# A change to a kernel

A Trainium2 kernel in raw Bass for eight cores. Each change is traced through the code before it is run; then its result is given, and at the end why.

## The inputs

From the reference program:

~~~python
kernel_name = 'mk_hybrid_d1_jaxref_1024_02ed6e'
~~~

The reference program's inputs, by name, type and shape, before any split over the cores:

~~~text
L0_attn_a_x: float32 [16, 2048, 1024]
L0_attn_a_Wq: float32 [1024, 1024]
L0_attn_a_bq: float32 [1024]
L0_attn_a_Wk: float32 [1024, 1024]
L0_attn_a_bk: float32 [1024]
L0_attn_a_Wv: float32 [1024, 1024]
L0_attn_a_bv: float32 [1024]
L0_attn_a_Wo: float32 [1024, 1024]
L0_attn_b_Wq: float32 [1024, 1024]
L0_attn_b_Wk: float32 [1024, 1024]
L0_attn_b_Wv: float32 [1024, 1024]
L0_attn_b_Wo: float32 [1024, 1024]
L0_attn_b_bo: float32 [1024]
L0_ffn_Wp1: float32 [1024, 128]
L0_ffn_bp1: float32 [128]
L0_ffn_Wp2: float32 [128, 8]
L0_ffn_bp2: float32 [8]
L0_ffn_W1: float32 [8, 1024, 2048]
L0_ffn_b1: float32 [8, 2048]
L0_ffn_W2: float32 [8, 2048, 1024]
L0_ffn_b2: float32 [8, 1024]
L0_ffn_Wo: float32 [1024, 1024]
L0_ffn_bo: float32 [1024]
~~~

## The kernel

This version passes the check below. Parts that the changes do not touch are left out, as marked.

~~~python
import numpy as np
from contextlib import ExitStack
import concourse.bass as bass
import concourse.mybir as mybir
from concourse.bass_utils import run_bass_kernel_spmd
from concourse.bass_core_rust import IndirectOffsetOnAxis
F32 = mybir.dt.float32
BF16 = mybir.dt.bfloat16
I32 = mybir.dt.int32
ALU = mybir.AluOpType
AX = mybir.AxisListType
AF = mybir.ActivationFunctionType
B, S, D = 16, 2048, 1024
H, HD = 16, 64
NSEQ = 2
NT = S // 128
NG = S // 512
NCH = D // 128
FF = 2048
NFC = FF // 128
NEXP, NAV = 8, 128
INV_SCALE_A = 1.0 / 32.0
SCALE_B = float(64 ** -0.25)
EPS_LN = 1e-5
EPS_B = 1e-6
TWO_PI_HI = float(np.float32(2 * np.pi))
TWO_PI_LO = float(2 * np.pi - np.float64(np.float32(2 * np.pi)))
KB = 1024
SEMS = (
# ... lines 30 to 44 left out
    "pmm",
    "pt1",
    "rope",
    "vmm",
    "vev",
    "qmm",
    "qev",
# ... lines 52 to 93 left out
class Table:
    def __init__(self):
        self.at = {}
        self.n = {}
        self.known = False
    def again(self):
        self.n = {}
        self.known = True
    def N(self, sem, key=None, by=1):
        self.n[sem] = self.n.get(sem, 0) + by
        if key is not None:
            self.at[sem, key] = self.n[sem]
        return by
    def V(self, sem, key):
        return self.at[sem, key] if self.known else self.at.get((sem, key), 1)
    def last(self, sem):
        return self.n[sem]
def emit(nc, T):
    N, V, last = T.N, T.V, T.last
    es = ExitStack()
    xin = nc.dram_tensor("xin", [NSEQ, S, D], F32, kind="ExternalInput")
    yout = nc.dram_tensor("yout", [NSEQ, S, D], F32, kind="ExternalOutput")
    xs = nc.dram_tensor("xs", [NSEQ, S, D], F32, kind="Internal")
    dr = {}
    for name, shape in [
        ("aWqT", [D, D]), ("aWkT", [D, D]), ("aWvT", [D, D]), ("aWoT", [D, D]),
        ("abq_fm", [128, NCH]), ("abk_fm", [128, NCH]), ("abv", [1, D]),
# ... lines 121 to 126 left out
    ]:
        dr[name] = nc.dram_tensor(name, shape, F32, kind="ExternalInput")
    sm = {name: es.enter_context(nc.semaphore(name)) for name in SEMS}
    place = [16512]
    def sb(name, shape, dt=F32):
        n = 4 if dt in (F32, I32) else 2
        for k in shape[1:]:
            n *= k
        t = nc.alloc_sbuf_tensor_at(name, shape, dt, offset=place[0])
        place[0] += (n + 31) // 32 * 32
        assert place[0] <= nc.sbuf_usable_end, name
        return t
    ident = sb("ident", [128, 128], BF16)
    psw = sb("psw", [128, 128], BF16)
    ones_b = sb("ones_b", [128, 64], BF16)
    one1 = sb("one1", [128, 1])
    mask2 = sb("mask2", [128, 2], BF16)
    rev8 = sb("rev8", [128, NEXP])
    grid = sb("grid", [128, NFC])
# ... lines 146 to 148 left out
    mv = sb("mv", [128, 8, 2])
    rn = sb("rn", [128, 8, 2])
    area = place[0]
    w_k, w_v, w_q, w_o = (sb(nm, [128, NCH, D], BF16) for nm in ("a_wk", "a_wv", "a_wq", "a_wo"))
    k_sb = sb("k_sb", [128, NCH, S], BF16)
    v_sb = sb("v_sb", [128, NT, D], BF16)
    ring5 = [sb(f"ring5_{i}", [128, NCH, 512], BF16) for i in range(5)]
    cos_t = sb("cos_t", [128, S], BF16)
    sin_t = sb("sin_t", [128, S], BF16)
    e_sb = sb("e_sb", [128, 4, 1024], BF16)
    pv_u = sb("pv_u", [128, 512])
    pv_s = sb("pv_s", [128, 512])
    raw = sb("raw", [128, 2, 512], BF16)
    rt1 = sb("rt1", [128, 2, 512], BF16)
    rt2 = sb("rt2", [128, 2, 512], BF16)
    a_xt = sb("a_xt", [128, 2, D])
    a_xn = sb("a_xn", [128, 1, D], BF16)
    bv_bc = sb("bv_bc", [128, D], BF16)
    bq_c = sb("bq_c", [128, NCH])
    bk_c = sb("bk_c", [128, NCH])
    place[0] = area + 64 * KB
    pos = sb("t_pos", [128, 512])
    ang = sb("t_ang", [128, 512])
    tq = sb("t_tq", [128, 512])
    tqi = sb("t_tqi", [128, 512], I32)
    tg1 = sb("t_g1", [128, 512])
    tsh = sb("t_sh", [128, 512])
    tcb = sb("t_cb", [128, 512])
    frow = sb("t_frow", [1, 128])
    fcol = sb("t_fcol", [128, 1])
    place[0] = area
    w1s = [sb(f"w1s{i}", [128, NCH, FF], BF16) for i in range(2)]
    w2s = sb("w2s", [128, NFC, D], BF16)
    wof = sb("wof", [128, NCH, D], BF16)
# ... lines 183 to 210 left out
    place[0] = area
# ... lines 212 to 230 left out
    wide = [es.enter_context(nc.psum_tensor(f"wide{i}", [128, 2, 512], F32)) for i in range(2)]
    bank = [es.enter_context(nc.psum_tensor(f"bank{i}", [128, 512], F32)) for i in range(4, 8)]
    half = [wide[0][:, 0, :], wide[0][:, 1, :], wide[1][:, 0, :], wide[1][:, 1, :]] + [b[:] for b in bank]
# ... lines 234 to 241 left out
    PH = ("a", "f", "b", "f")
    def all_of(e, n):
        if n >= 0:
            e.wait_ge(sm["res"], V("res", (n, "end")))
    def pool_init(g):
        g.memset(ident[:], 0.0).then_inc(sm["const"], N("const"))
        g.memset(psw[:], 0.0).then_inc(sm["const"], N("const"))
        g.memset(mask2[:], 1.0).then_inc(sm["const"], N("const"))
        g.wait_ge(sm["const"], last("const"))
        g.affine_select(out=ident[:], in_=ident[:], compare_op=ALU.not_equal,
                        fill=1.0, base=0, pattern=[[-1, 128]], channel_multiplier=1)
        p3 = psw[:].rearrange("p (i two) -> p i two", two=2)
        g.affine_select(out=p3[:, :, 0], in_=p3[:, :, 0], compare_op=ALU.not_equal,
                        fill=-1.0, base=-1, pattern=[[-2, 64]], channel_multiplier=1)
        g.affine_select(out=p3[:, :, 1], in_=p3[:, :, 1], compare_op=ALU.not_equal,
                        fill=1.0, base=0, pattern=[[-2, 64]], channel_multiplier=1)
        g.affine_select(out=mask2[:, 0:1], in_=mask2[:, 0:1], compare_op=ALU.is_ge,
                        fill=0.0, base=63, pattern=[[0, 1]], channel_multiplier=-1)
        g.memset(ones_b[:], 1.0)
        g.memset(one1[:], 1.0)
        g.memset(mhalf[:], -0.5)
        g.memset(lnk[:], float(-np.log(SCALE_B)))
        g.iota(pos[:], pattern=[[1, 512]], base=0, channel_multiplier=0, allow_small_or_imprecise_dtypes=True)
        g.iota(rev8[:], pattern=[[-1, NEXP]], base=NEXP, channel_multiplier=0,
               allow_small_or_imprecise_dtypes=True)
        g.iota(grid[:], pattern=[[128, NFC]], base=0, channel_multiplier=1,
               allow_small_or_imprecise_dtypes=True)
        f3 = frow[:].rearrange("p (h i two) -> p h i two", h=2, two=2)
        for i in range(32):
            ins = g.memset(f3[:, :, i, :], float(np.float32(10000.0 ** (-i / 32.0))))
        ins.then_inc(sm["const"], N("const", "all"))
    def pool_rstd(g, n, k):
        g.wait_ge(sm["lns"], V("lns", (n, k)))
        g.tensor_scalar(rn[:, k % 8, 0:1], mv[:, k % 8, 1:2], EPS_LN, None, ALU.add).then_inc(sm["lnr"], N("lnr"))
        g.wait_ge(sm["lnr"], last("lnr"))
        g.tensor_tensor(rn[:, k % 8, 0:1], rn[:, k % 8, 0:1], mhalf[:, 0:1], ALU.pow).then_inc(sm["lnr"], N("lnr"))
        g.wait_ge(sm["lnr"], last("lnr"))
        g.tensor_scalar(rn[:, k % 8, 1:2], mv[:, k % 8, 0:1], rn[:, k % 8, 0:1], -1.0, ALU.mult, ALU.mult
                        ).then_inc(sm["lnr"], N("lnr", (n, k)))
    def load_w(g, n, nm, dst, src):
        for hf in range(2):
            g.dma_start(dst[:, hf * 4:hf * 4 + 4, :],
                        src.rearrange("(c p) j -> p c j", p=128)[:, hf * 4:hf * 4 + 4, :]
                        ).then_inc(sm[f"{nm}{hf}"], N(f"{nm}{hf}", n, 16))
    def pool_attn_a(g, n):
        load_w(g, n, "wk", w_k, dr["aWkT"])
        load_w(g, n, "wv", w_v, dr["aWvT"])
        g.dma_start(bv_bc[:], dr["abv"][0:1, :].partition_broadcast(128)).then_inc(sm["bv"], N("bv", n, 16))
        load_w(g, n, "wq", w_q, dr["aWqT"])
        load_w(g, n, "wo", w_o, dr["aWoT"])
        for s in range(NSEQ):
            k0 = s * 2 * NT
            for tt in range(4):
                pool_rstd(g, n, k0 + tt)
            for g_ in range(NG):
                for c in range(NCH):
                    pool_cos(g, "kev", (s, "k", g_, c), c, g_)
                if g_ + 1 < NG:
                    for tl in range(4):
                        pool_rstd(g, n, k0 + (g_ + 1) * 4 + tl)
            for c in range(NCH):
                pool_cos(g, "kev", (s, "q", 0, c), c, 0)
            for g_ in range(1, NG):
                for c in range(NCH):
                    pool_cos(g, "qev", (s, "q", g_, c), c, g_)
    def pool_cos(g, sem, key, c, g_):
        g.wait_ge(sm[sem], V(sem, key))
        prev = before_chunk(key, 2)
        if prev:
            g.wait_ge(sm["rope"], V("rope", prev))
        g.tensor_tensor(rt1[:, c % 2, :], raw[:, c % 2, :], cos_t[:, g_ * 512:(g_ + 1) * 512], ALU.mult
                        ).then_inc(sm["pt1"], N("pt1", key))
    CHUNKS = [(s, k, g_, c) for s in range(NSEQ) for k, g_ in
              [("k", 0), ("k", 1), ("k", 2), ("k", 3), ("q", 0), ("q", 1), ("q", 2), ("q", 3)]
              for c in range(NCH)]
    def before_chunk(key, by):
        i = CHUNKS.index(key) - by
        return CHUNKS[i] if i >= 0 else None
# ... lines 320 to 397 left out
    def load_x(sy, n, k, xt, nslot, s, t):
        sy.dma_start(xt[:, k % nslot, :], rows(dsrc(n, s), t)
                     ).then_inc(sm[f"ld{k % nslot}"], N(f"ld{k % nslot}", (n, k), 16))
    def store_x(sy, n, k, xt, nslot, s, t):
        i = stores[0] % 4
        if stores[0] >= 4:
            sy.wait_ge(sm[f"sd{i}"], last(f"sd{i}"))
        T.at["slot", (n, k)] = i
        sy.dma_start(rows(ddst(n, s), t), xt[:, k % nslot, :]
                     ).then_inc(sm[f"sd{i}"], N(f"sd{i}", (n, k), 16))
        stores[0] += 1
    def stored(sy, n, k):
        i = T.at["slot", (n, k)]
        sy.wait_ge(sm[f"sd{i}"], V(f"sd{i}", (n, k)))
# ... lines 412 to 414 left out
    def sp_attn_a(sy, n):
        sy.dma_start(bq_c[:], dr["abq_fm"][:]).then_inc(sm["bq"], N("bq", n, 16))
        sy.dma_start(bk_c[:], dr["abk_fm"][:]).then_inc(sm["bk"], N("bk", n, 16))
        for s in range(NSEQ):
            k0 = s * 2 * NT
# ... lines 420 to 423 left out
                elif s > 0:
                    stored(sy, n, k - 2)
                load_x(sy, n, k, a_xt, 2, s, t)
            for t in range(NT):
                k = k0 + NT + t
                if t < 2:
                    sy.wait_ge(sm["lna"], V("lna", (n, k - 2)))
                else:
                    sy.wait_ge(sm["res"], V("res", (n, s, t - 2, 1)))
                    store_x(sy, n, k - 2, a_xt, 2, s, t - 2)
                    stored(sy, n, k - 2)
                load_x(sy, n, k, a_xt, 2, s, t)
            for t in range(NT - 2, NT):
                sy.wait_ge(sm["res"], V("res", (n, s, t, 1)))
                store_x(sy, n, k0 + NT + t, a_xt, 2, s, t)
    def sp_ffn(sy, n):
        all_of(sy, n - 1)
        all_stored(sy)
        for s in range(NSEQ):
            sy.dma_start(xl[:, s, :], dsrc(n, s)[S - 1:S, :].rearrange("o (c p) -> p (o c)", p=128),
                         allow_slow_non_contiguous=True).then_inc(sm["xl"], N("xl", (n, s), 16))
        sy.dma_start(wp1[:], dr["fWp1"].rearrange("(c p) f -> p c f", p=128)).then_inc(sm["rl0"], N("rl0", n, 16))
        sy.dma_start(bp1[:], dr["fbp1"][:]).then_inc(sm["rl1"], N("rl1", n, 16))
        sy.dma_start(wp2[:], dr["fWp2"][:]).then_inc(sm["rl2"], N("rl2", n, 16))
        sy.dma_start(bp2[:], dr["fbp2"][0:1, :].partition_broadcast(128)).then_inc(sm["rl3"], N("rl3", n, 16))
        sy.dma_start(bo_bc[:], dr["fbo"][0:1, :].partition_broadcast(128)).then_inc(sm["bo3"], N("bo3", n, 16))
# ... lines 450 to 481 left out
    def slot_x(s, g_):
        return ring5[(3 * s + g_) % 5]
    def slot_q(s, g_):
        return ring5[(3 * s + 4 + g_) % 5]
    def pe_a_flip(t, n, s, tt):
        k = s * 2 * NT + tt
        t.wait_ge(sm["lna"], V("lna", (n, k)))
        if tt > 1:
            t.wait_ge(sm["tra"], V("tra", (n, s, tt - 2)))
        pe_flip(t, a_xn[:, 0, :], 6 + tt % 2, "tr", (n, s, tt))
    def pe_chunk(t, n, s, kind, g_, c, w, wname):
        key = (s, kind, g_, c)
        prev = before_chunk(key, 2)
        if prev and prev[1:3] in (("k", 0), ("k", 1), ("k", 2), ("k", 3), ("q", 0)):
            t.wait_ge(sm["kev"], V("kev", prev))
        for cc in range(NCH):
            if c == 0 and cc % 4 == 0:
                t.wait_ge(sm[f"{wname}{cc // 4}"], V(f"{wname}{cc // 4}", n))
            ins = t.matmul(half[c % 2], w[:, cc, c * 128:(c + 1) * 128], slot_x(s, g_)[:, cc, :],
                           start=(cc == 0), stop=(cc == NCH - 1))
        ins.then_inc(sm["kmm"], N("kmm", key))
    def pe_swap(t, s, kind, g_, c):
        key = (s, kind, g_, c)
        t.wait_ge(sm["kev"], V("kev", key))
        prev = before_chunk(key, 2)
        if prev and prev[1:3] in (("k", 0), ("k", 1), ("k", 2), ("k", 3), ("q", 0)):
            t.wait_ge(sm["rope"], V("rope", (prev, "t2")))
        t.matmul(half[2 + c % 2], psw[:], raw[:, c % 2, :], start=True, stop=True
                 ).then_inc(sm["pmm"], N("pmm", key))
    def pe_attn_a(t, n, s):
        for tt in range(4):
            pe_a_flip(t, n, s, tt)
        for g_ in range(NG):
            t.wait_ge(sm["tra"], V("tra", (n, s, g_ * 4 + 3)))
            for c in range(NCH):
                pe_chunk(t, n, s, "k", g_, c, w_k, "wk")
                if c > 0:
                    pe_swap(t, s, "k", g_, c - 1)
            for u in range(8):
                tl, hf = u // 2, u % 2
                i = g_ * 8 + u
                if i > 1:
                    t.wait_ge(sm["vev"], V("vev", (s, i - 2)))
                for cc in range(NCH):
                    if u < 2 and g_ == 0 and cc % 4 == 0:
                        t.wait_ge(sm[f"wv{cc // 4}"], V(f"wv{cc // 4}", n))
                    ins = t.matmul(half[4 + u % 2], slot_x(s, g_)[:, cc, tl * 128:(tl + 1) * 128],
                                   w_v[:, cc, hf * 512:(hf + 1) * 512], start=(cc == 0), stop=(cc == NCH - 1))
                ins.then_inc(sm["vmm"], N("vmm", (s, i)))
                if u == 0:
                    pe_swap(t, s, "k", g_, NCH - 1)
                if g_ + 1 < NG and u in (4, 5, 6, 7):
                    pe_a_flip(t, n, s, (g_ + 1) * 4 + u - 4)
        for c in range(NCH):
            pe_chunk(t, n, s, "q", 0, c, w_q, "wq")
            if c > 0:
                pe_swap(t, s, "q", 0, c - 1)
        pe_swap(t, s, "q", 0, NCH - 1)
        t.wait_ge(sm["vev"], V("vev", (s, NG * 8 - 1)))
        t.wait_ge(sm["rope"], V("rope", (s, "q", 0, NCH - 1)))
        def place_of(i):
            return i // 128, i // 16 % 8, i % 16
        def scores(i):
            qg, hp, kc = place_of(i)
            if kc == 0 and qg > 0:
                t.wait_ge(sm["rope"], V("rope", (s, "q", qg, hp)))
            for hh in range(2):
                r = slice(hh * 64, hh * 64 + 64)
                ins = t.matmul(wide[i % 2][:, hh, :], k_sb[r, hp, kc * 128:(kc + 1) * 128],
                               slot_q(s, qg)[r, hp, :], start=True, stop=True)
            ins.then_inc(sm["st"], N("st", (s, i)))
        def values(i):
            qg, hp, kc = place_of(i)
            if kc == 0 and i > 0:
                t.wait_ge(sm["nev"], V("nev", (s, i // 16 - 1)))
            fl = dict(start=(kc == 0), stop=(kc == NT - 1), skip_group_check=True)
            for hh in range(2):
                r = slice(hh * 64, hh * 64 + 64)
                h0 = (2 * hp + hh) * 64
                t.matmul(half[4][r, :], v_sb[:, kc, h0:h0 + 64], e_sb[:, i % 4, hh * 512:(hh + 1) * 512],
                         tile_position=(0, hh * 64), **fl)
            for hh in range(2):
                r = slice(hh * 64, hh * 64 + 64)
                ins = t.matmul(half[5][r, :], ones_b[:], e_sb[:, i % 4, hh * 512:(hh + 1) * 512],
                               tile_position=(0, hh * 64), **fl)
            ins.then_inc(sm["pv"], N("pv", (s, i)))
        def out_mm(qg, u, cc, bk):
            tl, hf = u // 2, u % 2
            return t.matmul(half[bk], slot_q(s, qg)[:, cc, tl * 128:(tl + 1) * 128],
                            w_o[:, cc, hf * 512:(hf + 1) * 512], start=(cc == 0), stop=(cc == NCH - 1))
        def between(i):
            qg, r, kc = place_of(i)
            if kc < 8 and qg + 1 < NG:
                if kc == 0 and not (qg == 0 and r == 0):
                    t.wait_ge(sm["rope"], V("rope", (before_chunk((s, "q", qg + 1, r), 1), "t2")))
                ins = t.matmul(half[6], w_q[:, kc, r * 128:(r + 1) * 128], slot_x(s, qg + 1)[:, kc, :],
                               start=(kc == 0), stop=(kc == NCH - 1))
# ... lines 579 to 600 left out
        for i in range(n_st):
            t.wait_ge(sm["ex"], V("ex", (s, i)))
            if i + 2 < n_st:
                scores(i + 2)
            between(i)
            if i > 0:
                values(i - 1)
        values(n_st - 1)
        t.wait_ge(sm["nrm"], V("nrm", (s, NG * NCH - 1)))
        for u in range(8):
            if u > 0:
# ... lines 612 to 680 left out
    def pe_attn_b(t, n):
        all_of(t, n - 1)
        nj = NSEQ * NT
        C = [wide[1][:, 0, :].rearrange("p (c e) -> p c e", c=4), wide[1][:, 1, :].rearrange("p (c e) -> p c e", c=4)]
# ... lines 685 to 775 left out
                    ins.then_inc(sm["om"], N("om", (n, p, hf)))
    def pe_program(t):
        t.wait_ge(sm["const"], V("const", "all"))
        t.matmul(half[0][:, 0:1], frow[:], one1[0:1, :], start=True, stop=True).then_inc(sm["frq"], N("frq"))
        t.wait_ge(sm["tab"], V("tab", "fcol"))
        for s in range(NSEQ):
            pe_attn_a(t, 0, s)
        pe_ffn(t, 1)
        pe_attn_b(t, 2)
        pe_ffn(t, 3)
    def dve_init(v):
        def step(ins, key=None):
            ins.then_inc(sm["tab"], N("tab", key))
            v.wait_ge(sm["tab"], last("tab"))
        v.wait_ge(sm["const"], V("const", "all"))
        v.wait_ge(sm["frq"], last("frq") if T.known else 1)
        step(v.tensor_copy(fcol[:], half[0][:, 0:1]), "fcol")
        for b in range(NG):
            sl = slice(b * 512, (b + 1) * 512)
            step(v.tensor_scalar(ang[:], pos[:], float(b * 512), fcol[:], ALU.add, ALU.mult))
            step(v.tensor_scalar(tq[:], ang[:], float(1.0 / (2 * np.pi)), 0.5, ALU.mult, ALU.add))
            step(v.tensor_copy(tqi[:], tq[:]))
            step(v.tensor_copy(tq[:], tqi[:]))
            step(v.scalar_tensor_tensor(tcb[:], tq[:], -TWO_PI_HI, ang[:], ALU.mult, ALU.add))
            for lim, cmp, fix in ((np.pi, ALU.is_gt, ALU.add), (-np.pi, ALU.is_lt, ALU.subtract)):
                step(v.tensor_single_scalar(tg1[:], tcb[:], float(lim), cmp))
                step(v.tensor_tensor(tq[:], tq[:], tg1[:], fix))
            step(v.scalar_tensor_tensor(ang[:], tq[:], -TWO_PI_HI, ang[:], ALU.mult, ALU.add))
            step(v.tensor_scalar_mul(tq[:], tq[:], -TWO_PI_LO))
            step(v.tensor_add(ang[:], ang[:], tq[:]))
            v.tensor_scalar(ang[:], ang[:], float(np.pi), float(-np.pi), ALU.min, ALU.max
                            ).then_inc(sm["tab"], N("tab", (b, "ang")))
            v.wait_ge(sm["sin"], V("sin", (b, 1)))
            step(v.tensor_mul(tcb[:], tsh[:], tsh[:]))
            step(v.tensor_scalar(cos_t[:, sl], tcb[:], -2.0, 1.0, ALU.mult, ALU.add), (b, "end"))
    def dve_stats(v, n, k, xt, nslot):
        x = xt[:, k % nslot, :]
        v.wait_ge(sm[f"ld{k % nslot}"], V(f"ld{k % nslot}", (n, k)))
        for h2 in range(2):
            ins = v.bn_stats(st6[:, k % 8, h2, :], x[:, h2 * 512:(h2 + 1) * 512])
        ins.then_inc(sm["lns"], N("lns"))
        v.wait_ge(sm["lns"], last("lns"))
        v.bn_aggr(mv[:, k % 8, :], st6[:, k % 8, :, :]).then_inc(sm["lns"], N("lns", (n, k)))
    def dve_rotate(v, key, psem, bk, dst):
        s, kind, g_, c = key
        v.wait_ge(sm[psem], V(psem, key))
        v.tensor_tensor(rt2[:, c % 2, :], half[bk], sin_t[:, g_ * 512:(g_ + 1) * 512], ALU.mult
                        ).then_inc(sm["rope"], N("rope", (key, "t2")))
        v.wait_ge(sm["rope"], last("rope"))
        v.wait_ge(sm["pt1"], V("pt1", key))
        v.tensor_tensor(dst, rt1[:, c % 2, :], rt2[:, c % 2, :], ALU.add).then_inc(sm["rope"], N("rope", key))
    def dve_attn_a(v, n, s):
        k0 = s * 2 * NT
        for tt in range(4):
            dve_stats(v, n, k0 + tt, a_xt, 2)
        for g_ in range(NG):
            sl = slice(g_ * 512, (g_ + 1) * 512)
            for c in range(NCH):
                dve_rotate(v, (s, "k", g_, c), "pmm", 2 + c % 2, k_sb[:, c, sl])
            for u in range(8):
                i = g_ * 8 + u
                if u % 2 == 0 and g_ + 1 < NG:
                    dve_stats(v, n, k0 + (g_ + 1) * 4 + u // 2, a_xt, 2)
                v.wait_ge(sm["vmm"], V("vmm", (s, i)))
                if i == 0 and s == 0:
                    v.wait_ge(sm["bv"], V("bv", n))
                hf = u % 2
                v.tensor_tensor(v_sb[:, g_ * 4 + u // 2, hf * 512:(hf + 1) * 512], half[4 + hf],
                                bv_bc[:, hf * 512:(hf + 1) * 512], ALU.add).then_inc(sm["vev"], N("vev", (s, i)))
        for c in range(NCH):
            dve_rotate(v, (s, "q", 0, c), "pmm", 2 + c % 2, slot_q(s, 0)[:, c, :])
        def evict(i):
            v.wait_ge(sm["pv"], V("pv", (s, i * 16 + 15)))
            if i > 0:
                v.wait_ge(sm["nrm"], V("nrm", (s, i - 1)))
            v.tensor_copy(pv_s[:], half[5])
            v.tensor_copy(pv_u[:], half[4]).then_inc(sm["nev"], N("nev", (s, i)))
        def normalize(i):
            v.wait_ge(sm["nev"], last("nev"))
            v.reciprocal(pv_s[:], pv_s[:]).then_inc(sm["nrm"], N("nrm"))
            v.wait_ge(sm["nrm"], last("nrm"))
            v.tensor_tensor(slot_q(s, i // 8)[:, i % 8, :], pv_u[:], pv_s[:], ALU.mult
                            ).then_inc(sm["nrm"], N("nrm", (s, i)))
        def residual(u, bk):
            tt, hf = u // 2, u % 2
            k = k0 + NT + tt
            if hf == 0:
                v.wait_ge(sm[f"ld{k % 2}"], V(f"ld{k % 2}", (n, k)))
            v.wait_ge(sm["om"], V("om", (n, s, tt, hf)))
            x = a_xt[:, k % 2, hf * 512:(hf + 1) * 512]
            v.tensor_tensor(x, x, half[bk], ALU.add).then_inc(sm["res"], N("res", (n, s, tt, hf)))
        for i in range(NG * NCH + 1):
            qg, r = i // 8, i % 8
# ... lines 869 to 887 left out
        def step(ins, key=None):
            ins.then_inc(sm["rdv"], N("rdv", key))
            v.wait_ge(sm["rdv"], last("rdv"))
# ... lines 891 to 921 left out
    def dve_ffn(v, n):
        def flip_out(k):
            v.wait_ge(sm["tr"], V("tr", (n, k)))
            v.tensor_copy(f_xnT[k // 4 % 2][:, :, k % 4 * 128:(k % 4 + 1) * 128], flip(6 + k % 2)
                          ).then_inc(sm["trd"], N("trd", (n, k)))
        for k in range(4):
            dve_stats(v, n, k, f_xt, 8)
        dve_router(v, n)
        for k in range(4):
            flip_out(k)
        for G in range(2 * NG):
            for tl in range(4):
                k = G * 4 + tl
                if G + 1 < 2 * NG:
                    dve_stats(v, n, k + 4, f_xt, 8)
                v.wait_ge(sm["lnr"], V("lnr", (n, k)))
                v.tensor_scalar_add(r1[:, tl:tl + 1], rn[:, k % 8, 0:1], 1.0).then_inc(sm["prep"], N("prep"))
                v.wait_ge(sm["prep"], last("prep"))
                v.wait_ge(sm["lna"], V("lna", (n, k)))
                v.tensor_scalar(f_xt[:, k % 8, :], f_xt[:, k % 8, :], r1[:, tl:tl + 1], rn[:, k % 8, 1:2],
                                ALU.mult, ALU.add).then_inc(sm["prep"], N("prep", (n, k)))
            if G + 1 < 2 * NG:
                for tl in range(4):
                    flip_out((G + 1) * 4 + tl)
            for u in range(8):
                k, hf = G * 4 + u // 2, u % 2
                x = f_xt[:, k % 8, hf * 512:(hf + 1) * 512]
                v.wait_ge(sm["padd"], V("padd", (n, k)))
                v.wait_ge(sm["om"], V("om", (n, k, hf)))
                v.scalar_tensor_tensor(x, half[4 + hf], 0.3, x, ALU.mult, ALU.add
                                       ).then_inc(sm["res"], N("res", (n, k, hf)))
        T.at["res", (n, "end")] = last("res")
    def dve_attn_b(v, n):
# ... lines 955 to 959 left out
        def residual(j):
            v.wait_ge(sm["padd"], V("padd", (n, j)))
            for hf in range(2):
                x = b_xt[:, j % 6, hf * 512:(hf + 1) * 512]
                v.wait_ge(sm["om"], V("om", (n, j, hf)))
                v.tensor_tensor(x, x, half[6 + hf], ALU.add).then_inc(sm["res"], N("res", (n, j, hf)))
        for j in range(2):
            dve_stats(v, n, j, b_xt, 6)
        for j in range(nj + 2):
# ... lines 969 to 987 left out
            if j < nj:
# ... lines 989 to 1000 left out
                v.reduce_sum(sm16[:], eq[:, j % 2, :].rearrange("p (h d) -> p h d", h=H), axis=AX.X
                             ).then_inc(sm["qsm"], N("qsm"))
                v.wait_ge(sm["qsm"], last("qsm"))
                v.reciprocal(sm16[:], sm16[:]).then_inc(sm["qsm"], N("qsm", (n, j, "rec")))
                v.wait_ge(sm["kex"], V("kex", (n, j)))
# ... lines 1006 to 1010 left out
                    dve_stats(v, n, j + 2, b_xt, 6)
        T.at["res", (n, "end")] = last("res")
    def dve_program(v):
        dve_init(v)
        for s in range(NSEQ):
            dve_attn_a(v, 0, s)
        dve_ffn(v, 1)
        dve_attn_b(v, 2)
        dve_ffn(v, 3)
    def act_init(a):
        for b in range(NG):
            a.wait_ge(sm["tab"], V("tab", (b, "ang")))
            if b > 0:
                a.wait_ge(sm["tab"], V("tab", (b - 1, "end")))
            a.activation(tsh[:], ang[:], AF.Sin, scale=0.5).then_inc(sm["sin"], N("sin", (b, 0)))
            a.activation(sin_t[:, b * 512:(b + 1) * 512], ang[:], AF.Sin).then_inc(sm["sin"], N("sin", (b, 1)))
    def act_ln(a, n, k, xt, nslot, xn, nxn):
        a.wait_ge(sm["lnr"], V("lnr", (n, k)))
        a.activation(xn[:, k % nxn, :], xt[:, k % nslot, :], AF.Identity,
                     bias=rn[:, k % 8, 1:2], scale=rn[:, k % 8, 0:1]).then_inc(sm["lna"], N("lna", (n, k)))
    def act_attn_a(a, n, s):
        k0 = s * 2 * NT
        def tile(tt):
            if tt > 0:
                a.wait_ge(sm["tr"], V("tr", (n, s, tt - 1)))
            act_ln(a, n, k0 + tt, a_xt, 2, a_xn, 1)
        def flip_out(tt):
            a.wait_ge(sm["tr"], V("tr", (n, s, tt)))
            a.copy(slot_x(s, tt // 4)[:, :, tt % 4 * 128:(tt % 4 + 1) * 128], flip(6 + tt % 2)
                   ).then_inc(sm["tra"], N("tra", (n, s, tt)))
        def chunk(kind, g_, c, bias):
            key = (s, kind, g_, c)
            a.wait_ge(sm["kmm"], V("kmm", key))
            prev = before_chunk(key, 2)
            if prev:
                psem = "pmm" if prev[1] == "k" or prev[2] == 0 else "qpm"
                a.wait_ge(sm[psem], V(psem, prev))
                a.wait_ge(sm["pt1"], V("pt1", prev))
            a.activation(raw[:, c % 2, :], half[c % 2], AF.Identity, bias=bias[:, c:c + 1]
                         ).then_inc(sm["kev"], N("kev", key))
        for tt in range(4):
            tile(tt)
            flip_out(tt)
        a.wait_ge(sm["bk"], V("bk", n))
        a.wait_ge(sm["bq"], V("bq", n))
        for g_ in range(NG):
            for c in range(NCH):
                chunk("k", g_, c, bk_c)
            if g_ + 1 < NG:
                for tl in range(4):
                    tile((g_ + 1) * 4 + tl)
                    flip_out((g_ + 1) * 4 + tl)
        for c in range(NCH):
            chunk("q", 0, c, bq_c)
        for i in range(NG * NCH * NT):
            a.wait_ge(sm["st"], V("st", (s, i)))
            if i >= 4:
                a.wait_ge(sm["pv"], V("pv", (s, i - 4)))
            elif s > 0:
                a.wait_ge(sm["pv"], V("pv", (s - 1, NG * NCH * NT - 4 + i)))
            a.activation(e_sb[:, i % 4, :], wide[i % 2][:].rearrange("p a b -> p (a b)"), AF.Exp, scale=INV_SCALE_A
                         ).then_inc(sm["ex"], N("ex", (s, i)))
    def act_ffn(a, n):
        def tile(k):
            if k > 1:
                a.wait_ge(sm["tr"], V("tr", (n, k - 2)))
            act_ln(a, n, k, f_xt, 8, f_xn, 2)
# ... lines 1078 to 1106 left out
    def act_attn_b(a, n):
        nj = NSEQ * NT
        att8 = half[4].rearrange("p (c t) -> p c t", c=NCH)
        def tile(j):
            if j > 1:
                a.wait_ge(sm["tr"], V("tr", (n, j - 2)))
            act_ln(a, n, j, b_xt, 6, b_xn, 2)
        def flip_out(j):
            a.wait_ge(sm["tr"], V("tr", (n, j)))
            if j > 1:
                a.wait_ge(sm["bv_"], V("bv_", (n, j - 2, 1)))
            a.copy(b_xnT[:, j % 2, :, :], flip(5)).then_inc(sm["tra"], N("tra", (n, j)))
# ... lines 1119 to 1141 left out
        for j in range(nj + 1):
# ... lines 1143 to 1146 left out
            if j < nj:
# ... lines 1148 to 1158 left out
                for hf in range(2):
                    a.wait_ge(sm["bv_"], V("bv_", (n, j, hf)))
                    a.copy(vb[:, j % 2, hf * 512:(hf + 1) * 512], half[hf]).then_inc(sm["vcp"], N("vcp", (n, j, hf)))
            if p >= 0:
                attention_out(p, 1)
# ... lines 1164 to 1167 left out
            if j + 2 < nj:
                tile(j + 2)
    def act_program(a):
        act_init(a)
        for s in range(NSEQ):
            act_attn_a(a, 0, s)
        act_ffn(a, 1)
        act_attn_b(a, 2)
        act_ffn(a, 3)
# ... lines 1177 to 1228 left out
    for core in range(ncores):
# ... lines 1230 to 1232 left out
~~~

## The check

Each version is built for the chip and then run in the instruction-level simulator with its race detector on. The run must end, and the outputs must be finite and agree with the reference within bounds. A version can fail by a data race, a semaphore race, a deadlock, NaN or inf, wrong values, a read of memory that it has not written, or a refusal by the build. The simulator fills memory that was never written with NaN and refuses most reads of bytes that still belong to an earlier tile.

## Change 1, to the kernel above

~~~diff
--- before.py
+++ after.py
@@ -45,6 +45,8 @@
     "pmm",
     "pt1",
     "rope",
+    "ones",
+    "wks", "wr0", "wr1",
     "vmm",
     "vev",
     "qmm",
@@ -114,6 +116,7 @@
     xin = nc.dram_tensor("xin", [NSEQ, S, D], F32, kind="ExternalInput")
     yout = nc.dram_tensor("yout", [NSEQ, S, D], F32, kind="ExternalOutput")
     xs = nc.dram_tensor("xs", [NSEQ, S, D], F32, kind="Internal")
+    wks = nc.dram_tensor("wks", [128, NCH, D], BF16, kind="Internal")
     dr = {}
     for name, shape in [
         ("aWqT", [D, D]), ("aWkT", [D, D]), ("aWvT", [D, D]), ("aWoT", [D, D]),
@@ -138,7 +141,6 @@
         return t
     ident = sb("ident", [128, 128], BF16)
     psw = sb("psw", [128, 128], BF16)
-    ones_b = sb("ones_b", [128, 64], BF16)
     one1 = sb("one1", [128, 1])
     mask2 = sb("mask2", [128, 2], BF16)
     rev8 = sb("rev8", [128, NEXP])
@@ -149,24 +151,28 @@
     mv = sb("mv", [128, 8, 2])
     rn = sb("rn", [128, 8, 2])
     area = place[0]
-    w_k, w_v, w_q, w_o = (sb(nm, [128, NCH, D], BF16) for nm in ("a_wk", "a_wv", "a_wq", "a_wo"))
+    w_v, w_q, w_o = (sb(nm, [128, NCH, D], BF16) for nm in ("a_wv", "a_wq", "a_wo"))
     k_sb = sb("k_sb", [128, NCH, S], BF16)
-    v_sb = sb("v_sb", [128, NT, D], BF16)
+    v_at = place[0]
+    w_k = sb("a_wk", [128, NCH, D], BF16)
+    place[0] = v_at
+    v_sb = sb("v_sb", [128, NT, NCH, 192], BF16)
     ring5 = [sb(f"ring5_{i}", [128, NCH, 512], BF16) for i in range(5)]
     cos_t = sb("cos_t", [128, S], BF16)
     sin_t = sb("sin_t", [128, S], BF16)
     e_sb = sb("e_sb", [128, 4, 1024], BF16)
-    pv_u = sb("pv_u", [128, 512])
+    pv_x = sb("pv_x", [128, 2, 512])
+    bv_bc = sb("bv_bc", [128, D], BF16)
+    place[0] -= 2 * KB
     pv_s = sb("pv_s", [128, 512])
     raw = sb("raw", [128, 2, 512], BF16)
     rt1 = sb("rt1", [128, 2, 512], BF16)
     rt2 = sb("rt2", [128, 2, 512], BF16)
     a_xt = sb("a_xt", [128, 2, D])
     a_xn = sb("a_xn", [128, 1, D], BF16)
-    bv_bc = sb("bv_bc", [128, D], BF16)
     bq_c = sb("bq_c", [128, NCH])
     bk_c = sb("bk_c", [128, NCH])
-    place[0] = area + 64 * KB
+    place[0] = area + 48 * KB
     pos = sb("t_pos", [128, 512])
     ang = sb("t_ang", [128, 512])
     tq = sb("t_tq", [128, 512])
@@ -174,8 +180,11 @@
     tg1 = sb("t_g1", [128, 512])
     tsh = sb("t_sh", [128, 512])
     tcb = sb("t_cb", [128, 512])
+    tcs = sb("t_cs", [128, 2, 512], BF16)
+    sels = sb("t_sels", [128, NG, 128], BF16)
     frow = sb("t_frow", [1, 128])
     fcol = sb("t_fcol", [128, 1])
+    poff = sb("t_poff", [128, 1])
     place[0] = area
     w1s = [sb(f"w1s{i}", [128, NCH, FF], BF16) for i in range(2)]
     w2s = sb("w2s", [128, NFC, D], BF16)
@@ -247,6 +256,7 @@
         g.memset(ident[:], 0.0).then_inc(sm["const"], N("const"))
         g.memset(psw[:], 0.0).then_inc(sm["const"], N("const"))
         g.memset(mask2[:], 1.0).then_inc(sm["const"], N("const"))
+        g.memset(sels[:], 0.0).then_inc(sm["const"], N("const"))
         g.wait_ge(sm["const"], last("const"))
         g.affine_select(out=ident[:], in_=ident[:], compare_op=ALU.not_equal,
                         fill=1.0, base=0, pattern=[[-1, 128]], channel_multiplier=1)
@@ -257,18 +267,27 @@
                         fill=1.0, base=0, pattern=[[-2, 64]], channel_multiplier=1)
         g.affine_select(out=mask2[:, 0:1], in_=mask2[:, 0:1], compare_op=ALU.is_ge,
                         fill=0.0, base=63, pattern=[[0, 1]], channel_multiplier=-1)
-        g.memset(ones_b[:], 1.0)
+        for b in range(NG):
+            s4 = sels[:, b, :].rearrange("p (h i two) -> p h i two", h=2, two=2)
+            g.affine_select(out=s4, in_=s4, compare_op=ALU.not_equal, fill=1.0, base=-32 * b,
+                            pattern=[[0, 2], [-1, 32], [0, 2]], channel_multiplier=1)
+        g.memset(v_sb[:, 6:, :, 64:128], 1.0)
         g.memset(one1[:], 1.0)
         g.memset(mhalf[:], -0.5)
         g.memset(lnk[:], float(-np.log(SCALE_B)))
         g.iota(pos[:], pattern=[[1, 512]], base=0, channel_multiplier=0, allow_small_or_imprecise_dtypes=True)
         g.iota(rev8[:], pattern=[[-1, NEXP]], base=NEXP, channel_multiplier=0,
                allow_small_or_imprecise_dtypes=True)
-        g.iota(grid[:], pattern=[[128, NFC]], base=0, channel_multiplier=1,
+        ins = g.iota(grid[:], pattern=[[128, NFC]], base=0, channel_multiplier=1,
                allow_small_or_imprecise_dtypes=True)
-        f3 = frow[:].rearrange("p (h i two) -> p h i two", h=2, two=2)
+        ins.then_inc(sm["const"], N("const"))
+        for b in range(NG):
+            g.wait_ge(sm["const"], last("const"))
+            g.memset(poff[32 * b:32 * b + 32, :], float(512 * b)).then_inc(sm["const"], N("const"))
+        g.wait_ge(sm["const"], last("const"))
+        f3 = frow[:].rearrange("p (b i) -> p b i", b=NG)
         for i in range(32):
-            ins = g.memset(f3[:, :, i, :], float(np.float32(10000.0 ** (-i / 32.0))))
+            ins = g.memset(f3[:, :, i], float(np.float32(10000.0 ** (-i / 32.0))))
         ins.then_inc(sm["const"], N("const", "all"))
     def pool_rstd(g, n, k):
         g.wait_ge(sm["lns"], V("lns", (n, k)))
@@ -286,19 +305,24 @@
     def pool_attn_a(g, n):
         load_w(g, n, "wk", w_k, dr["aWkT"])
         load_w(g, n, "wv", w_v, dr["aWvT"])
-        g.dma_start(bv_bc[:], dr["abv"][0:1, :].partition_broadcast(128)).then_inc(sm["bv"], N("bv", n, 16))
         load_w(g, n, "wq", w_q, dr["aWqT"])
         load_w(g, n, "wo", w_o, dr["aWoT"])
         for s in range(NSEQ):
             k0 = s * 2 * NT
+            if s > 0:
+                g.wait_ge(sm["nrm"], V("nrm", (s - 1, NG * NCH - 1)))
+            g.dma_start(bv_bc[:], dr["abv"][0:1, :].partition_broadcast(128)).then_inc(sm["bv"], N("bv", (n, s), 16))
             for tt in range(4):
                 pool_rstd(g, n, k0 + tt)
             for g_ in range(NG):
                 for c in range(NCH):
+                    if g_ + 1 < NG and c % 2 == 1:
+                        pool_rstd(g, n, k0 + (g_ + 1) * 4 + c // 2)
                     pool_cos(g, "kev", (s, "k", g_, c), c, g_)
-                if g_ + 1 < NG:
-                    for tl in range(4):
-                        pool_rstd(g, n, k0 + (g_ + 1) * 4 + tl)
+            g.wait_ge(sm["pmm"], V("pmm", (s, "k", NG - 1, NCH - 1)))
+            if s == 0:
+                g.wait_ge(sm["wks"], V("wks", n))
+            g.memset(v_sb[:, 0:6, :, 64:128], 1.0).then_inc(sm["ones"], N("ones", s))
             for c in range(NCH):
                 pool_cos(g, "kev", (s, "q", 0, c), c, 0)
             for g_ in range(1, NG):
@@ -424,6 +448,10 @@
                 elif s > 0:
                     stored(sy, n, k - 2)
                 load_x(sy, n, k, a_xt, 2, s, t)
+                if s == 0 and t == 8:
+                    for hf in range(2):
+                        sy.wait_ge(sm[f"wk{hf}"], V(f"wk{hf}", n))
+                    sy.dma_start(wks[:], w_k[:]).then_inc(sm["wks"], N("wks", n, 16))
             for t in range(NT):
                 k = k0 + NT + t
                 if t < 2:
@@ -433,6 +461,12 @@
                     store_x(sy, n, k - 2, a_xt, 2, s, t - 2)
                     stored(sy, n, k - 2)
                 load_x(sy, n, k, a_xt, 2, s, t)
+            if s == 0:
+                sy.wait_ge(sm["wks"], V("wks", n))
+                sy.wait_ge(sm["pv"], V("pv", (s, NG * NCH * NT - 1)))
+                for hf in range(2):
+                    sy.dma_start(w_k[:, hf * 4:hf * 4 + 4, :], wks[:, hf * 4:hf * 4 + 4, :]
+                                 ).then_inc(sm[f"wr{hf}"], N(f"wr{hf}", n, 16))
             for t in range(NT - 2, NT):
                 sy.wait_ge(sm["res"], V("res", (n, s, t, 1)))
                 store_x(sy, n, k0 + NT + t, a_xt, 2, s, t)
@@ -508,36 +542,46 @@
             t.wait_ge(sm["rope"], V("rope", (prev, "t2")))
         t.matmul(half[2 + c % 2], psw[:], raw[:, c % 2, :], start=True, stop=True
                  ).then_inc(sm["pmm"], N("pmm", key))
+    def pe_tables(t):
+        t.wait_ge(sm["tab"], V("tab", "cos"))
+        t.wait_ge(sm["sin"], V("sin", "sin"))
+        for i in range(2 * NG):
+            if i > 1:
+                t.wait_ge(sm["sin"], V("sin", i - 2))
+            t.matmul(half[4 + i % 2], sels[:, i // 2, :], tcs[:, i % 2, :], start=True, stop=True
+                     ).then_inc(sm["frq"], N("frq", i))
     def pe_attn_a(t, n, s):
         for tt in range(4):
             pe_a_flip(t, n, s, tt)
+        if s == 0:
+            pe_tables(t)
         for g_ in range(NG):
             t.wait_ge(sm["tra"], V("tra", (n, s, g_ * 4 + 3)))
             for c in range(NCH):
-                pe_chunk(t, n, s, "k", g_, c, w_k, "wk")
-                if c > 0:
-                    pe_swap(t, s, "k", g_, c - 1)
-            for u in range(8):
-                tl, hf = u // 2, u % 2
-                i = g_ * 8 + u
-                if i > 1:
-                    t.wait_ge(sm["vev"], V("vev", (s, i - 2)))
-                for cc in range(NCH):
-                    if u < 2 and g_ == 0 and cc % 4 == 0:
-                        t.wait_ge(sm[f"wv{cc // 4}"], V(f"wv{cc // 4}", n))
-                    ins = t.matmul(half[4 + u % 2], slot_x(s, g_)[:, cc, tl * 128:(tl + 1) * 128],
-                                   w_v[:, cc, hf * 512:(hf + 1) * 512], start=(cc == 0), stop=(cc == NCH - 1))
-                ins.then_inc(sm["vmm"], N("vmm", (s, i)))
-                if u == 0:
-                    pe_swap(t, s, "k", g_, NCH - 1)
-                if g_ + 1 < NG and u in (4, 5, 6, 7):
-                    pe_a_flip(t, n, s, (g_ + 1) * 4 + u - 4)
+                pe_chunk(t, n, s, "k", g_, c, w_k, "wr" if s else "wk")
+                if (g_, c) != (0, 0):
+                    pe_swap(t, *before_chunk((s, "k", g_, c), 1))
+                if g_ + 1 < NG and c >= 4:
+                    pe_a_flip(t, n, s, (g_ + 1) * 4 + c - 4)
+        for i in range(NG * 8):
+            g_, tl, hf = i // 8, i // 2 % 4, i % 2
+            if i > 1:
+                t.wait_ge(sm["vev"], V("vev", (s, i - 2)))
+            for cc in range(NCH):
+                if i < 2 and cc % 4 == 0:
+                    t.wait_ge(sm[f"wv{cc // 4}"], V(f"wv{cc // 4}", n))
+                ins = t.matmul(half[4 + hf], slot_x(s, g_)[:, cc, tl * 128:(tl + 1) * 128],
+                               w_v[:, cc, hf * 512:(hf + 1) * 512], start=(cc == 0), stop=(cc == NCH - 1))
+            ins.then_inc(sm["vmm"], N("vmm", (s, i)))
+            if i == 0:
+                pe_swap(t, s, "k", NG - 1, NCH - 1)
         for c in range(NCH):
             pe_chunk(t, n, s, "q", 0, c, w_q, "wq")
             if c > 0:
                 pe_swap(t, s, "q", 0, c - 1)
         pe_swap(t, s, "q", 0, NCH - 1)
         t.wait_ge(sm["vev"], V("vev", (s, NG * 8 - 1)))
+        t.wait_ge(sm["ones"], V("ones", s))
         t.wait_ge(sm["rope"], V("rope", (s, "q", 0, NCH - 1)))
         def place_of(i):
             return i // 128, i // 16 % 8, i % 16
@@ -552,18 +596,11 @@
             ins.then_inc(sm["st"], N("st", (s, i)))
         def values(i):
             qg, hp, kc = place_of(i)
-            if kc == 0 and i > 0:
-                t.wait_ge(sm["nev"], V("nev", (s, i // 16 - 1)))
-            fl = dict(start=(kc == 0), stop=(kc == NT - 1), skip_group_check=True)
             for hh in range(2):
-                r = slice(hh * 64, hh * 64 + 64)
-                h0 = (2 * hp + hh) * 64
-                t.matmul(half[4][r, :], v_sb[:, kc, h0:h0 + 64], e_sb[:, i % 4, hh * 512:(hh + 1) * 512],
-                         tile_position=(0, hh * 64), **fl)
-            for hh in range(2):
-                r = slice(hh * 64, hh * 64 + 64)
-                ins = t.matmul(half[5][r, :], ones_b[:], e_sb[:, i % 4, hh * 512:(hh + 1) * 512],
-                               tile_position=(0, hh * 64), **fl)
+                if kc == 0 and i > 0:
+                    t.wait_ge(sm["nev"], V("nev", (s, i // 16 - 1, hh)))
+                ins = t.matmul(half[4 + hh], v_sb[:, kc, hp, hh * 64:hh * 64 + 128], e_sb[:, i % 4, hh * 512:(hh + 1) * 512],
+                               start=(kc == 0), stop=(kc == NT - 1))
             ins.then_inc(sm["pv"], N("pv", (s, i)))
         def out_mm(qg, u, cc, bk):
             tl, hf = u // 2, u % 2
@@ -602,8 +639,10 @@
             t.wait_ge(sm["ex"], V("ex", (s, i)))
             if i + 2 < n_st:
                 scores(i + 2)
+            if i % 16 == 2:
+                values(i - 2)
             between(i)
-            if i > 0:
+            if i > 0 and i % 16 != 1:
                 values(i - 1)
         values(n_st - 1)
         t.wait_ge(sm["nrm"], V("nrm", (s, NG * NCH - 1)))
@@ -776,38 +815,33 @@
                     ins.then_inc(sm["om"], N("om", (n, p, hf)))
     def pe_program(t):
         t.wait_ge(sm["const"], V("const", "all"))
-        t.matmul(half[0][:, 0:1], frow[:], one1[0:1, :], start=True, stop=True).then_inc(sm["frq"], N("frq"))
-        t.wait_ge(sm["tab"], V("tab", "fcol"))
+        t.matmul(half[0][:, 0:1], frow[:], one1[0:1, :], start=True, stop=True).then_inc(sm["frq"], N("frq", "col"))
         for s in range(NSEQ):
             pe_attn_a(t, 0, s)
         pe_ffn(t, 1)
         pe_attn_b(t, 2)
         pe_ffn(t, 3)
-    def dve_init(v):
+    def dve_tables(v):
         def step(ins, key=None):
             ins.then_inc(sm["tab"], N("tab", key))
             v.wait_ge(sm["tab"], last("tab"))
-        v.wait_ge(sm["const"], V("const", "all"))
-        v.wait_ge(sm["frq"], last("frq") if T.known else 1)
-        step(v.tensor_copy(fcol[:], half[0][:, 0:1]), "fcol")
-        for b in range(NG):
-            sl = slice(b * 512, (b + 1) * 512)
-            step(v.tensor_scalar(ang[:], pos[:], float(b * 512), fcol[:], ALU.add, ALU.mult))
-            step(v.tensor_scalar(tq[:], ang[:], float(1.0 / (2 * np.pi)), 0.5, ALU.mult, ALU.add))
-            step(v.tensor_copy(tqi[:], tq[:]))
-            step(v.tensor_copy(tq[:], tqi[:]))
-            step(v.scalar_tensor_tensor(tcb[:], tq[:], -TWO_PI_HI, ang[:], ALU.mult, ALU.add))
-            for lim, cmp, fix in ((np.pi, ALU.is_gt, ALU.add), (-np.pi, ALU.is_lt, ALU.subtract)):
-                step(v.tensor_single_scalar(tg1[:], tcb[:], float(lim), cmp))
-                step(v.tensor_tensor(tq[:], tq[:], tg1[:], fix))
-            step(v.scalar_tensor_tensor(ang[:], tq[:], -TWO_PI_HI, ang[:], ALU.mult, ALU.add))
-            step(v.tensor_scalar_mul(tq[:], tq[:], -TWO_PI_LO))
-            step(v.tensor_add(ang[:], ang[:], tq[:]))
-            v.tensor_scalar(ang[:], ang[:], float(np.pi), float(-np.pi), ALU.min, ALU.max
-                            ).then_inc(sm["tab"], N("tab", (b, "ang")))
-            v.wait_ge(sm["sin"], V("sin", (b, 1)))
-            step(v.tensor_mul(tcb[:], tsh[:], tsh[:]))
-            step(v.tensor_scalar(cos_t[:, sl], tcb[:], -2.0, 1.0, ALU.mult, ALU.add), (b, "end"))
+        v.wait_ge(sm["frq"], V("frq", "col"))
+        step(v.tensor_copy(fcol[:], half[0][:, 0:1]))
+        step(v.tensor_scalar(ang[:], pos[:], poff[:], fcol[:], ALU.add, ALU.mult))
+        step(v.tensor_scalar(tq[:], ang[:], float(1.0 / (2 * np.pi)), 0.5, ALU.mult, ALU.add))
+        step(v.tensor_copy(tqi[:], tq[:]))
+        step(v.tensor_copy(tq[:], tqi[:]))
+        step(v.scalar_tensor_tensor(tcb[:], tq[:], -TWO_PI_HI, ang[:], ALU.mult, ALU.add))
+        for lim, cmp, fix in ((np.pi, ALU.is_gt, ALU.add), (-np.pi, ALU.is_lt, ALU.subtract)):
+            step(v.tensor_single_scalar(tg1[:], tcb[:], float(lim), cmp))
+            step(v.tensor_tensor(tq[:], tq[:], tg1[:], fix))
+        step(v.scalar_tensor_tensor(ang[:], tq[:], -TWO_PI_HI, ang[:], ALU.mult, ALU.add))
+        step(v.tensor_scalar_mul(tq[:], tq[:], -TWO_PI_LO))
+        step(v.tensor_add(ang[:], ang[:], tq[:]))
+        step(v.tensor_scalar(ang[:], ang[:], float(np.pi), float(-np.pi), ALU.min, ALU.max), "ang")
+        v.wait_ge(sm["sin"], V("sin", "half"))
+        step(v.tensor_mul(tcb[:], tsh[:], tsh[:]))
+        step(v.tensor_scalar(tcs[:, 0, :], tcb[:], -2.0, 1.0, ALU.mult, ALU.add), "cos")
     def dve_stats(v, n, k, xt, nslot):
         x = xt[:, k % nslot, :]
         v.wait_ge(sm[f"ld{k % nslot}"], V(f"ld{k % nslot}", (n, k)))
@@ -828,34 +862,46 @@
         k0 = s * 2 * NT
         for tt in range(4):
             dve_stats(v, n, k0 + tt, a_xt, 2)
+        if s == 0:
+            dve_tables(v)
         for g_ in range(NG):
             sl = slice(g_ * 512, (g_ + 1) * 512)
             for c in range(NCH):
+                if g_ + 1 < NG and c % 2 == 0:
+                    dve_stats(v, n, k0 + (g_ + 1) * 4 + c // 2, a_xt, 2)
+                if s == 0 and g_ == 0 and c == 0:
+                    v.wait_ge(sm["sin"], V("sin", 2 * NG - 1))
                 dve_rotate(v, (s, "k", g_, c), "pmm", 2 + c % 2, k_sb[:, c, sl])
-            for u in range(8):
-                i = g_ * 8 + u
-                if u % 2 == 0 and g_ + 1 < NG:
-                    dve_stats(v, n, k0 + (g_ + 1) * 4 + u // 2, a_xt, 2)
-                v.wait_ge(sm["vmm"], V("vmm", (s, i)))
-                if i == 0 and s == 0:
-                    v.wait_ge(sm["bv"], V("bv", n))
-                hf = u % 2
-                v.tensor_tensor(v_sb[:, g_ * 4 + u // 2, hf * 512:(hf + 1) * 512], half[4 + hf],
-                                bv_bc[:, hf * 512:(hf + 1) * 512], ALU.add).then_inc(sm["vev"], N("vev", (s, i)))
+        for i in range(NG * 8):
+            tt, hf = i // 2, i % 2
+            v.wait_ge(sm["vmm"], V("vmm", (s, i)))
+            if i == 0:
+                v.wait_ge(sm["bv"], V("bv", (n, s)))
+                v.wait_ge(sm["wks"], V("wks", n))
+            v.tensor_tensor(v_sb[:, tt, hf * 4:hf * 4 + 4, :].rearrange("p c (b d) -> p c b d", b=3)[:, :, 0:3:2, :],
+                            half[4 + hf].rearrange("p (c b d) -> p c b d", c=4, b=2),
+                            bv_bc[:, hf * 512:(hf + 1) * 512].rearrange("p (c b d) -> p c b d", c=4, b=2),
+                            ALU.add).then_inc(sm["vev"], N("vev", (s, i)))
         for c in range(NCH):
             dve_rotate(v, (s, "q", 0, c), "pmm", 2 + c % 2, slot_q(s, 0)[:, c, :])
         def evict(i):
             v.wait_ge(sm["pv"], V("pv", (s, i * 16 + 15)))
             if i > 0:
                 v.wait_ge(sm["nrm"], V("nrm", (s, i - 1)))
-            v.tensor_copy(pv_s[:], half[5])
-            v.tensor_copy(pv_u[:], half[4]).then_inc(sm["nev"], N("nev", (s, i)))
+            for hh in range(2):
+                v.tensor_copy(pv_x[:, hh, :], half[4 + hh]).then_inc(sm["nev"], N("nev", (s, i, hh)))
         def normalize(i):
+            dst = slot_q(s, i // 8)[:, i % 8, :]
             v.wait_ge(sm["nev"], last("nev"))
+            v.tensor_copy(pv_s[0:64, :], pv_x[64:128, 0, :])
+            v.tensor_copy(pv_s[64:128, :], pv_x[0:64, 1, :]).then_inc(sm["nrm"], N("nrm"))
+            v.wait_ge(sm["nrm"], last("nrm"))
             v.reciprocal(pv_s[:], pv_s[:]).then_inc(sm["nrm"], N("nrm"))
             v.wait_ge(sm["nrm"], last("nrm"))
-            v.tensor_tensor(slot_q(s, i // 8)[:, i % 8, :], pv_u[:], pv_s[:], ALU.mult
-                            ).then_inc(sm["nrm"], N("nrm", (s, i)))
+            for hh in range(2):
+                r = slice(hh * 64, hh * 64 + 64)
+                ins = v.tensor_tensor(dst[r, :], pv_x[r, hh, :], pv_s[r, :], ALU.mult)
+            ins.then_inc(sm["nrm"], N("nrm", (s, i)))
         def residual(u, bk):
             tt, hf = u // 2, u % 2
             k = k0 + NT + tt
@@ -1011,19 +1057,19 @@
                     dve_stats(v, n, j + 2, b_xt, 6)
         T.at["res", (n, "end")] = last("res")
     def dve_program(v):
-        dve_init(v)
         for s in range(NSEQ):
             dve_attn_a(v, 0, s)
         dve_ffn(v, 1)
         dve_attn_b(v, 2)
         dve_ffn(v, 3)
-    def act_init(a):
-        for b in range(NG):
-            a.wait_ge(sm["tab"], V("tab", (b, "ang")))
-            if b > 0:
-                a.wait_ge(sm["tab"], V("tab", (b - 1, "end")))
-            a.activation(tsh[:], ang[:], AF.Sin, scale=0.5).then_inc(sm["sin"], N("sin", (b, 0)))
-            a.activation(sin_t[:, b * 512:(b + 1) * 512], ang[:], AF.Sin).then_inc(sm["sin"], N("sin", (b, 1)))
+    def act_tables(a):
+        a.wait_ge(sm["tab"], V("tab", "ang"))
+        a.activation(tsh[:], ang[:], AF.Sin, scale=0.5).then_inc(sm["sin"], N("sin", "half"))
+        a.activation(tcs[:, 1, :], ang[:], AF.Sin).then_inc(sm["sin"], N("sin", "sin"))
+        for i in range(2 * NG):
+            b, dst = i // 2, (cos_t, sin_t)[i % 2]
+            a.wait_ge(sm["frq"], V("frq", i))
+            a.copy(dst[:, b * 512:(b + 1) * 512], half[4 + i % 2]).then_inc(sm["sin"], N("sin", i))
     def act_ln(a, n, k, xt, nslot, xn, nxn):
         a.wait_ge(sm["lnr"], V("lnr", (n, k)))
         a.activation(xn[:, k % nxn, :], xt[:, k % nslot, :], AF.Identity,
@@ -1051,15 +1097,20 @@
         for tt in range(4):
             tile(tt)
             flip_out(tt)
+        if s == 0:
+            act_tables(a)
         a.wait_ge(sm["bk"], V("bk", n))
         a.wait_ge(sm["bq"], V("bq", n))
         for g_ in range(NG):
             for c in range(NCH):
+                if g_ + 1 < NG and c in (2, 4, 6, 7):
+                    tt = (g_ + 1) * 4 + (c // 2 - 1 if c < 7 else 3)
+                    if tt > (g_ + 1) * 4:
+                        flip_out(tt - 1)
+                    tile(tt)
                 chunk("k", g_, c, bk_c)
             if g_ + 1 < NG:
-                for tl in range(4):
-                    tile((g_ + 1) * 4 + tl)
-                    flip_out((g_ + 1) * 4 + tl)
+                flip_out((g_ + 1) * 4 + 3)
         for c in range(NCH):
             chunk("q", 0, c, bq_c)
         for i in range(NG * NCH * NT):
@@ -1168,7 +1219,6 @@
             if j + 2 < nj:
                 tile(j + 2)
     def act_program(a):
-        act_init(a)
         for s in range(NSEQ):
             act_attn_a(a, 0, s)
         act_ffn(a, 1)
~~~

### Trace

1. Hunks in diff order.
 - New semaphores `ones`, `wks`, `wr0`, `wr1`, and a DRAM scratch `wks` in bf16.
 - `ones_b` goes. `w_k` now shares bytes with `v_sb`, which becomes [128,16,8,192].
 - `pv_u` becomes `pv_x`, and `bv_bc` shares bytes with `pv_s`.
 - The tables start at `area + 48 KB` and gain `tcs`, `sels`, `poff`.
 - Pool init builds `sels`, `poff`, a new `frow` layout and ones in `v_sb`.
 - Pool reloads `bv_bc` per s, moves `pool_rstd`, and writes the low ones.
 - SP saves and restores `w_k`.
 - PE gains `pe_tables` (banks 4, 5), runs all K before all V, and merges the sum into `values`, which moves at i%16 of 1 and 2.
 - DVE and ACT follow: tables, stats, `evict`, `normalize`.

2. Space. Before, four weights (64 KiB), `k_sb` (32) and `v_sb` (32) took 128 KiB. After, three weights (48), `k_sb` (32) and `v_sb` (16·8·192·2 = 49152 B = 48 KiB) take 128 KiB. `pv_x` 4096 + `pv_s` 2048, with `bv_bc` under `pv_s`, equals the old 2048·3. `ones_b` frees 128 B, so the total falls.

3. Tables. Offset 48 KiB is the start of `k_sb`. Seven 2 KiB tiles, `tcs` 2 KiB, `sels` 1 KiB, `frow` 512 B and two 32 B columns give 17984 B, inside 32 KiB. Can `k_sb` be written while they are in use? DVE waits `V("sin", 2 * NG - 1)` before its first rotate. That is ACT's last copy, which follows PE matmul 7, so `sels` and `tcs` have been read; the other readers finished earlier in the chain.

4. Table values. `fcol[p]` is the frequency p%32, and `poff` is 512b on partitions 32b..32b+31, legal starts. `ang` = (pos + 512b)·freq. `sels` is one where p = 32b + i for column h·64 + 2i + two, which is the old frequency layout. A product of 1.0 with one bf16 value is exact, so `cos_t` and `sin_t` keep their values. The two pointer scalars `poff`, `fcol` share one dtype, fp32; the Trainium skill requires the same dtype of two such scalars in one Vector instruction.

5. Removed waits. DVE no longer waits on `const`, but `V("frq", "col")` comes from a matmul that PE issues after waiting `const` all (4 + 1 + 4 + 1 = 10). PE no longer waits for the `fcol` copy out of half[0]. Its next write there is chunk 0, after `pe_tables`, whose `tab` "cos" wait follows that copy. In `pe_tables`, matmul i waits `sin` i−2, so each bank has been read before its rewrite. Pool reads `cos_t` after `kev`, incremented by an ACT instruction behind the copies; ACT is strict FIFO.

6. `w_k` under `v_sb`. A kc row is 3072 B, so 16384 B touches kc 0..5. The init memset starts at kc 6 (byte 18432), clear of the weight load. The first `v_sb` write waits `vmm` (s,0), which PE issues after every K chunk; matmuls complete in program order, so the weight reads are over. The save is covered by the DVE wait on `wks`. The low ones wait `pmm` (s,k,3,7), issued after V matmul 0, and `wks`. Restore waits `wks` and `pv` (0,511), the last reader. K chunks for s = 1 wait `wr0`/`wr1`, and DVE and Pool follow PE there.

7. Pool ones and DVE values on kc 0..5 run together. DVE writes columns 0:64 and 128:192 (`[:, :, 0:3:2, :]`), Pool 64:128. The bytes are disjoint, though interleaved; a detector using enclosing ranges would object, and nothing printed says it does. PE waits both `vev` (s,31) and `ones`.

8. `bv_bc` under `pv_s`. At s = 0 the reads end at V step 31, before DVE itself writes `pv_s`. At s = 1 Pool waits `nrm` (0,31), the last `pv_s` read. DVE waits `bv` 32 before using it. Could Pool's wait block that normalize? Pool has finished all s = 0 cosine work by then, so no.

9. K loop by hand, first group. ACT at c=2 does `tile`: Pool made rstd 0 at its c=1, needing DVE stats at c=0. ACT at c=4 waits `tr` of tile 0; PE issues it after chunk 4 (needs `kev` 2) and swap 3 (needs `kev` 3, `rope` t2 of 1), all earlier. At c=6 tile 1 comes from PE c=5, whose swap 4 needs `kev` 4, present. At c=7 `flip_out` of tile 2 comes from PE c=6, and `tile` of tile 3 needs rstd 3 at Pool c=7, behind cosine 6, which needs `kev` 6 and `rope` 4: available. PE at c=7 then flips tile 3, and ACT evicts it after chunk 7. The next group's chunk 0 comes before swap 7 and needs `kev` 6 only. No cycle appears. Last group: swap 31 follows V matmul 0; V 2 waits `vev` 0, which follows DVE's rotate of chunk 31. It proceeds.

10. Slots. V reads x groups 0..3 after all K: for s=0 rings 0..3 with q in 4, for s=1 rings 3,4,0,1 with q in 2. All five are distinct, so keeping every x group is covered.

11. `values`. hh=0 takes V0|ones, so output rows 0:64 are values and 64:128 sums; hh=1 takes ones|V1, reversed. `normalize` copies the sums from rows 64:128 and 0:64 across, waits, inverts, waits, then multiplies equal row ranges. Starts are quadrant aligned and the copies have one input. `evict` increments `nev` per bank and PE waits per bank, so PE on bank 4 and DVE on bank 5 do not meet.

12. Reorder. i=16 runs `values(15)`; i=17 none; i=18 runs 16 then 17. Is an e slot starved? `ex` 18 needs `pv` 14 and `ex` 19 needs `pv` 15, both issued by i=16; `ex` 20 needs `pv` 16, from i=18. `values(16)` waits `nev` (s,0) after between(17), the same predecessors as before. i=511 runs 510, then 511 follows. Each runs once.

13. Unseen lines: parts of `between`, `dve_attn_a`, `sp_attn_a` and `pool_ffn`'s gating of the shared area cannot be checked.

14. The riskiest new access is the `v_sb` write over `w_k`, closed by `v.wait_ge(sm["vmm"], ...)` with `v.wait_ge(sm["wks"], ...)`. No printed fault remains; the forecast is a pass, with leftover risk in hidden gating and the interleaved ones write.

Verdict before the run: it passes the check (chance of passing: 82 in 100).

### Result

The version passed the check. It also gave the right result on a Trainium2 chip.

## Why change 1 passed

A near version failed with a data race:

~~~text
RaceCondition: Serialization hazard (Pool instruction with Q7 core 2 writing SBUF partitions 32-47 then Pool instruction with Q7 core 0 writing SBUF partitions 32-47): the earlier instruction is Pool instruction #15 and engine Pool is only synchronized with Pool instructions through #8 when the current instruction issues; two Q7 cores both reading, or both writing, the same 16 SBUF partitions at the same time can corrupt data and hang the Pool engine (seen on trn2 hardware). Make the Pool engine wait for the earlier instruction's completion before it issues the current one.
Earlier instruction:
[cut]
~~~

From that version to this one (the hunks that bear on the fault; 8 others are left out):

~~~diff
--- before.py
+++ after.py
@@ -272,5 +272,4 @@
             g.affine_select(out=s4, in_=s4, compare_op=ALU.not_equal, fill=1.0, base=-32 * b,
                             pattern=[[0, 2], [-1, 32], [0, 2]], channel_multiplier=1)
-            g.memset(poff[32 * b:32 * b + 32, :], float(512 * b))
         g.memset(v_sb[:, 6:, :, 64:128], 1.0)
         g.memset(one1[:], 1.0)
@@ -280,6 +279,11 @@
         g.iota(rev8[:], pattern=[[-1, NEXP]], base=NEXP, channel_multiplier=0,
                allow_small_or_imprecise_dtypes=True)
-        g.iota(grid[:], pattern=[[128, NFC]], base=0, channel_multiplier=1,
+        ins = g.iota(grid[:], pattern=[[128, NFC]], base=0, channel_multiplier=1,
                allow_small_or_imprecise_dtypes=True)
+        ins.then_inc(sm["const"], N("const"))
+        for b in range(NG):
+            g.wait_ge(sm["const"], last("const"))
+            g.memset(poff[32 * b:32 * b + 32, :], float(512 * b)).then_inc(sm["const"], N("const"))
+        g.wait_ge(sm["const"], last("const"))
         f3 = frow[:].rearrange("p (b i) -> p b i", b=NG)
         for i in range(32):
~~~

The easiest place to break is `poff`, filled by four Pool memsets at starts 0, 32, 64 and 96. Pool cores count from the operand's start partition. In `poff[32 * b:32 * b + 32, :]` with b = 1, core 0 writes partitions 32-47. In a memset or `affine_select` starting at partition 0, core 2 writes them.

The near version placed each `poff` memset directly behind the `sels` `affine_select`, with no wait. Its message reports core 2, then core 0, writing 32-47, with Pool synchronized only through #8. The earlier instruction, #15, is likely the b = 1 `affine_select` on `sels`; the message text is cut.

This version moves the memsets behind `ins.then_inc(sm["const"], N("const"))` on the `grid` iota. It puts `g.wait_ge(sm["const"], last("const"))` before each, and once more before the `frow` memsets. The iota completes only when all cores have signalled, and each core runs in order, so earlier start-0 work is finished as well.

The deciding rule, that two cores must not write the same 16 partitions at once, comes from the message. The Trainium skill's GPSIMD page supplies its ground: consecutive Pool instructions are not a barrier between Q7 cores. That page's own example is a stale read.

The other eight differing hunks are not printed, and no run shown here tests them separately.

The trace in hindsight. The forecast was right, but the trace missed the riskiest place. Step 4 passed `poff` with "legal starts" and never asked which core writes which partitions; step 5 counted the `const` increments (10, correct) without saying why the waits between them exist.

Step 9 is false in "needs `kev` 6 only": chunk 0 of the next group also sits behind `t.wait_ge(sm["tra"], V("tra", (n, s, g_ * 4 + 3)))`, met by ACT after its chunk 7. The conclusion of no cycle still holds.

The pass settles step 7's doubt about interleaved columns for this checker. Step 13 rested on left-out lines. Step 6's `wks` and `vmm` reasoning and step 12's order of the `values` calls agree with the code. Step 12 is false in "the same predecessors as before": `values(16)` used to run at i = 17 right after `between(17)`, and it now runs at i = 18, so it also sits behind the wait on `ex` 18 and behind `scores(20)`. That adds no cycle, because `ex` 18 needs only `scores(18)` and `pv` 14, both issued by i = 16.

To carry over. When a change adds Pool instructions whose operands start at a partition other than 0, work out which Q7 core touches which 16 partitions in each neighbouring Pool instruction, and look for a completion wait wherever two different cores share them.
